# A change to a kernel

A Trainium2 kernel in raw Bass. Each change is traced through the code before it is run; then its result is given, and at the end why.

## The inputs

From the reference program:

~~~python
kernel_name = 'mk_conv_attn_hybrid_d4_conv_nchw512_r4_3b1ea1'
~~~

The reference program's inputs, by name, type and shape:

~~~text
x: float32 [256, 128, 7, 7]
L0_conv_gamma: float32 [128]
L0_conv_beta: float32 [128]
L0_conv_w_qkv: float32 [128, 384]
L0_conv_rel_table: float32 [13, 13, 8]
L0_conv_w_out: float32 [128, 128]
L0_conv_b_out: float32 [128]
L1_conv_gn_scale: float32 [128]
L1_conv_gn_bias: float32 [128]
L1_conv_wq: float32 [128, 128]
L1_conv_bq: float32 [128]
L1_conv_wk: float32 [128, 128]
L1_conv_bk: float32 [128]
L1_conv_wv: float32 [128, 128]
L1_conv_bv: float32 [128]
L1_conv_wp: float32 [128, 128]
L1_conv_bp: float32 [128]
L2_ffn_Wg: float32 [128, 8]
L2_ffn_bg: float32 [8]
L2_ffn_W1: float32 [8, 128, 192]
L2_ffn_b1: float32 [8, 192]
L2_ffn_W2: float32 [8, 192, 128]
L2_ffn_b2: float32 [8, 128]
L3_attn_Wq: float32 [128, 128]
L3_attn_bq: float32 [128]
L3_attn_Wk: float32 [128, 128]
L3_attn_bk: float32 [128]
L3_attn_Wv: float32 [128, 128]
L3_attn_bv: float32 [128]
L3_ffn_Wr: float32 [8, 128]
L3_ffn_br: float32 [8]
L3_ffn_W1: float32 [8, 128, 512]
L3_ffn_b1: float32 [8, 512]
L3_ffn_W2: float32 [8, 512, 128]
L3_ffn_b2: float32 [8, 128]
~~~

## The kernel

This version passes the check below. Parts that the changes do not touch are left out, as marked.

~~~python
from contextlib import ExitStack
import concourse.bass as bass
from concourse import mybir
F32 = mybir.dt.float32
F32R = mybir.dt.float32r
U32 = mybir.dt.uint32
ALU = mybir.AluOpType
ACT = mybir.ActivationFunctionType
AX_X = mybir.AxisListType.X
C = 128
N = 49
IMAGES = 256
GI = 8
T = GI * N
NG = IMAGES // GI
PAIRS = GI // 2
# ... lines 17 to 20 left out
B1 = 64
R = B1 + N
# ... lines 23 to 25 left out
def due(count):
    assert isinstance(count, int) or count.min_val > 0, "a wait that could be for nothing"
    return not isinstance(count, int) or count > 0
def over_groups(eng, body, head=2, tail=2):
    for g in range(head):
        body(g, g % 2)
    with eng.Fori(head // 2, (NG - tail) // 2) as i:
        for j in range(2):
            body(i * 2 + j, j)
    for g in range(NG - tail, NG):
        body(g, g % 2)
def exists(g):
    return not isinstance(g, int) or g < NG
def cols(g):
    return bass.ds(g * T, T) if not isinstance(g, int) else slice(g * T, g * T + T)
# ... lines 41 to 43 left out
    def __init__(self, nc, prefix):
        self.nc, self.prefix, self.held = nc, prefix, []
# ... lines 46 to 60 left out
        def _(sp):
            for dst, src in loads:
                sp.dma_start(dst, src).then_inc(loaded, 16)
            sp.wait_ge(loaded, 16 * len(loads))
def heads_phase(nc, sh, a, kind, x_in):
# ... lines 66 to 69 left out
    SW = HEADS * sum(widths)
    NS = len(scales)
    X, ident, mean_w = sh.X, sh.ident, sh.mean_w
    with ExitStack() as ctx:
        def sb(name, shape, dt=F32):
            return ctx.enter_context(nc.sbuf_tensor(f"{kind}_{name}", shape, dt))
        sem = ctx.enter_context(PhaseSemaphores(nc, kind))
        pj = [ctx.enter_context(nc.psum_tensor(f"{kind}_pj{i}", [C, 512], F32)) for i in range(2)]
        vps = ctx.enter_context(nc.psum_tensor(f"{kind}_vps", [C, 4, C], F32))
        sps = [ctx.enter_context(nc.psum_tensor(f"{kind}_sps{i}", [C, 512], F32)) for i in range(2)]
        ptps = ctx.enter_context(nc.psum_tensor(f"{kind}_ptps", [C, 512], F32))
        ops_ = [ctx.enter_context(nc.psum_tensor(f"{kind}_ops{i}", [C, 512], F32)) for i in range(2)]
# ... lines 82 to 85 left out
        cen = [sb(f"cen{i}", [C, T]) for i in range(2)]
        sq = sb("sq", [C, T])
        rs = sb("rs", [C, T])
        xn = [sb(f"xn{i}", [C, T]) for i in range(2)]
        twice = sb("twice", [C, GI, 2, N])
        qt = [sb(f"qt{i}", [C, T]) for i in range(2)]
        kt = sb("kt", [C, T])
        kbd = [sb(f"kbd{i}", [C, GI, HEADS, N]) for i in range(2)]
        vbd = [sb(f"vbd{i}", [S2, GI, C]) for i in range(2)]
        sc = [sb(f"sc{i}", [R, SW]) for i in range(2)]
        pr = [sb(f"pr{i}", [R, SW]) for i in range(4)]
        mx = [sb(f"mx{i}", [R, NS * HEADS]) for i in range(2)]
        sm = [sb(f"sm{i}", [R, NS * HEADS]) for i in range(2)]
        rc = [sb(f"rc{i}", [R, NS * HEADS]) for i in range(2)]
        pt = [sb(f"pt{i}", [S2, HP * R]) for i in range(2)]
        ot = sb("ot", [C, T])
# ... lines 102 to 109 left out
        wloaded, wready, bmm = sem("weights_loaded"), sem("weights_ready"), sem("bias_products")
        x_loaded = [sem(f"x_loaded{i}") for i in range(2)]
        mean_done, cen_done, sq_done, var_done = sem("mean"), sem("centred"), sem("squared"), sem("variance")
        ln_done, rs_done, xn_done, pos_done = sem("logvar"), sem("rstd"), sem("normed"), sem("positioned")
        q_mm, k_mm, q_done, k_done, kbd_done = sem("q_mm"), sem("k_mm"), sem("q_out"), sem("k_out"), sem("kbd")
        v_mm, v_done, twice_done = sem("v_mm"), sem("v_out"), sem("twice")
        s_mm, add_done, max_done, sub_done, exp_done = sem("s_mm"), sem("biased"), sem("maxed"), sem("shifted"), sem("exped")
        sum_done, rec_done, prob_done, merged = sem("summed"), sem("recip"), sem("probs"), sem("merged")
        t_mm, t_done, pv_mm, o_done, out_mm, res_done = sem("t_mm"), sem("t_out"), sem("pv_mm"), sem("o_out"), sem("out_mm"), sem("residual")
# ... lines 119 to 121 left out
        block = ctx.enter_context(nc.Block())
# ... lines 123 to 152 left out
            def mean(g, j):
                if not exists(g):
                    return
                landed(pe, g, j)
                if due(g):
                    pe.wait_ge(q_done, g)
                pe.matmul(pj[0][:, 0:T], mean_w[:, :], X[:, cols(g)], start=True, stop=True).then_inc(mean_done, 1)
            def var(g, j):
                if not exists(g):
                    return
                pe.wait_ge(sq_done, g + 1)
                pe.wait_ge(cen_done, g + 1)
                pe.matmul(pj[0][:, 0:T], mean_w[:, :], sq[:, :], start=True, stop=True).then_inc(var_done, 1)
# ... lines 166 to 222 left out
            def out(g):
                if not window or (isinstance(g, int) and g < 0):
                    return
                pe.wait_ge(o_done, g + 1)
                pe.wait_ge(k_done, g + 3 if exists(g + 2) else NG)
                if due(g):
                    pe.wait_ge(res_done, g)
                pe.matmul(pj[1][:, 0:T], wo[:, :], ot[:, :], start=True, stop=True).then_inc(out_mm, 1)
# ... lines 231 to 269 left out
        def _(dve):
# ... lines 271 to 377 left out
            def body(g, j):
# ... lines 379 to 396 left out
        def _(pool):
# ... lines 398 to 407 left out
            def probs(n, p):
                pool.wait_ge(rec_done, n + 1)
                for i in range(NS):
                    v = pr[p][:, offs[i]:offs[i] + HEADS * widths[i]].rearrange("q (h k) -> q h k", h=HEADS)
                    last = pool.tensor_tensor(v, v, rc[p % 2][:, i * HEADS:(i + 1) * HEADS][:, :, None].to_broadcast([R, HEADS, widths[i]]),
# ... lines 413 to 423 left out
            def body(g, j):
                for p in range(PAIRS):
                    probs(g * PAIRS + p, p)
                    keys(g + 1, 1 - j, p)
            over_groups(pool, body)
        @block.scalar
        def _(act):
            act.preload_act_table_set(EXP_SET)
            act.wait_ge(wready, 4)
            def square(g, j):
                if not exists(g):
                    return
                act.wait_ge(cen_done, g + 1)
                if due(g):
                    act.wait_ge(var_done, g)
                act.activation(sq[:, :], cen[j][:, :], ACT.Square).then_inc(sq_done, 1)
            def rstd(g, j):
# ... lines 441 to 463 left out
            def expo(g, j, p):
                if not exists(g):
                    return
                n = g * PAIRS + p
                act.wait_ge(sub_done, n + 1)
                if due(n - 3):
                    act.wait_ge(t_mm, n - 3)
                act.activation(pr[p][:, :], sc[p % 2][:, :], ACT.Exp).then_inc(exp_done, 1)
            def turned(n, p):
                if isinstance(n, int) and n < 0:
                    return
                act.wait_ge(t_mm, n + 1)
                if due(n - 1):
                    act.wait_ge(pv_mm, n - 1)
                act.activation(pt[p % 2][:, :], ptps[0:S2, 0:HP * R], ACT.Copy).then_inc(t_done, 1)
            def o_out(g, j):
                if isinstance(g, int) and g < 0:
                    return
                act.wait_ge(pv_mm, (g + 1) * PAIRS)
                if window:
                    if due(g):
                        act.wait_ge(out_mm, g)
                    act.activation(ot[:, :], ops_[j][:, 0:T], ACT.Copy).then_inc(o_done, 1)
                else:
                    if due(g):
                        act.wait_ge(res_done, g)
                    act.activation(ot[:, :], ops_[j][:, 0:T], ACT.Identity, bias=b_use[:, 2:3],
                                   scale=1.0 / NS).then_inc(o_done, 1)
            square(0, 0)
            rstd(0, 0)
            q_out(0, 0)
            square(1, 1)
            rstd(1, 1)
            expo(0, 0, 0)
            def body(g, j):
                for p in range(PAIRS):
# ... lines 500 to 510 stand in the diff
                        square(g + 2, j)
                    if p == 3:
                        rstd(g + 2, j)
# ... lines 514 to 565 stand in the diff
                for dst, src in loads:
                    sp.dma_start(dst, src).then_inc(wloaded, 16)
        @block.tensor
        def _(pe):
            if conv:
                pe.wait_ge(wloaded, 16 * len(loads))
                for m in range(3):
                    last = pe.matmul(sps[:, m:m + 1], w[:, m * C:(m + 1) * C], b_in[:, 5:6], start=(m == 0), stop=True,
                                     skip_group_check=True)
                last.then_inc(bmm, 1)
                pe.wait_ge(wready, 2)
# ... lines 577 to 695 stand in the diff
                dve.tensor_tensor(b_use[:, 0:3], sps[:, 0:3], b_in[:, 0:3], ALU.add).then_inc(wready, 1)
                dve.tensor_scalar(w[:, 0:3 * C], w[:, 0:3 * C], b_in[:, 4:5], None, ALU.mult).then_inc(wready, 1)
# ... lines 698 to 833 stand in the diff
                    act.wait_ge(s_mm, g)
# ... lines 835 to 873 stand in the diff
    with ExitStack() as ctx:
        def sb(name, shape, dt=F32):
            return ctx.enter_context(nc.sbuf_tensor(f"{kind}_{name}", shape, dt))
        def ps(name, shape):
            return ctx.enter_context(nc.psum_tensor(f"{kind}_{name}", shape, F32))
        sem = ctx.enter_context(PhaseSemaphores(nc, kind))
        NT = T // TT
        mean_ps = [ps(f"mean{i}", [C, 512]) for i in range(2)]
        var_ps = [ps(f"var{i}", [C, 512]) for i in range(2)]
        log_ps = [ps(f"log{i}", [TT, 512]) for i in range(2)]
        gt_ps = [ps(f"gt{i}", [C, 512]) for i in range(2)]
        cen = [sb(f"cen{i}", [C, T]) for i in range(2)]
        sq = sb("sq", [C, T])
        rs = [sb(f"rs{i}", [C, T]) for i in range(2)]
        xn = [sb(f"xn{i}", [C, T]) for i in range(2)]
# ... lines 889 to 899 left out
        mean_done, cen_done, sq_done, var_done = sem("mean"), sem("centred"), sem("squared"), sem("variance")
        ln_done, rs_done, xn_done, keep_done = sem("logvar"), sem("rstd"), sem("normed"), sem("kept")
        log_mm, exp_done, gt_mm, hi_done, gt_done = sem("logits"), sem("exped"), sem("turned"), sem("high"), sem("split")
        small = sem("small_steps")
        stored = [sem(f"stored{i}") for i in range(2)]
        STEPS = 11
        block = ctx.enter_context(nc.Block())
        @block.tensor
        def _(pe):
            def mean(g, j):
                if not exists(g):
                    return
                if due(g - 1):
                    pe.wait_ge(cen_done, g - 1)
                pe.matmul(mean_ps[j][:, 0:T], mean_w[:, :], X[:, cols(g)], start=True, stop=True).then_inc(mean_done, 1)
            def var(g, j):
                if not exists(g):
                    return
                pe.wait_ge(sq_done, g + 1)
                if due(g - 1):
                    pe.wait_ge(ln_done, g - 1)
                pe.matmul(var_ps[j][:, 0:T], mean_w[:, :], sq[:, :], start=True, stop=True).then_inc(var_done, 1)
            def logits(g, j):
# ... lines 923 to 925 left out
                for t in range(NT):
                    last = pe.matmul(log_ps[j][:, t * EXPERTS:(t + 1) * EXPERTS], xn[j][:, t * TT:(t + 1) * TT], wg[:, :],
                                     start=True, stop=True, skip_group_check=True)
                last.then_inc(log_mm, 1)
            def turn(g, j):
# ... lines 931 to 935 left out
                for t in range(NT):
                    last = pe.transpose(gt_ps[j][0:EXPERTS, t * TT:(t + 1) * TT], comb[j][:, t, :], ident[0:TT, 0:TT])
# ... lines 938 to 941 left out
            def body(g, j):
                mean(g + 2, j)
                logits(g, j)
                var(g + 1, 1 - j)
                turn(g - 1, 1 - j)
# ... lines 947 to 949 left out
        def _(act):
            act.preload_act_table_set(EXP_SET)
            def square(g, j):
                if not exists(g):
                    return
                act.wait_ge(cen_done, g + 1)
                if due(g):
                    act.wait_ge(var_done, g)
                act.activation(sq[:, :], cen[j][:, :], ACT.Square).then_inc(sq_done, 1)
            def rstd(g, j):
# ... lines 960 to 969 left out
            def body(g, j):
                square(g + 1, 1 - j)
                rstd(g + 1, 1 - j)
                act.wait_ge(xn_done, g + 1)
                act.activation(XN[:, cols(g)], xn[j][:, :], ACT.Copy).then_inc(keep_done, 1)
                act.wait_ge(small, g * STEPS + 4)
                act.activation(ex[j][:, :], gap[j][:, :], ACT.Exp).then_inc(exp_done, 1)
            over_groups(act, body)
        @block.vector
        def _(dve):
            def centre(g, j):
# ... lines 981 to 988 left out
            def norm(g, j):
# ... lines 990 to 1000 left out
            def choose(g, j):
# ... lines 1002 to 1005 left out
                for t in range(NT):
                    last = dve.max(top[:, t, :], lg[:, t, :])
                step(g, 2, last)
                split(g - 1, 1 - j)
                for t in range(NT):
                    last = dve.max_index(idx[:, t, :], top[:, t, :], lg[:, t, :])
# ... lines 1012 to 1041 left out
            def body(g, j):
                norm(g + 1, 1 - j)
                choose(g, j)
                weigh(g, j)
# ... lines 1046 to 1058 left out
def experts_phase(nc, sh, kind, gates_dram, w1, b1, w2, b2, func, out_dram):
    X, XN = sh.X, sh.XN
    F = w1.shape[1]
    NC = F // C
    PIECE = 512
# ... lines 1064 to 1067 left out
    with ExitStack() as ctx:
        def sb(name, shape, dt=F32):
            return ctx.enter_context(nc.sbuf_tensor(f"{kind}_{name}", shape, dt))
        def ps(name, shape):
            return ctx.enter_context(nc.psum_tensor(f"{kind}_{name}", shape, F32))
        sem = ctx.enter_context(PhaseSemaphores(nc, kind))
        hps = [ps(f"hps{i}", [C, 512]) for i in range(4)]
        gps = [ps(f"gps{i}", [C, 512]) for i in range(2)]
        ops_ = [ps(f"ops{i}", [C, 512]) for i in range(2)]
# ... lines 1077 to 1099 left out
        hh_done, h_split, o_mm, res_done, stored = sem("hh"), sem("h_split"), sem("out_mm"), sem("residual"), sem("stored")
        block = ctx.enter_context(nc.Block())
# ... lines 1102 to 1129 left out
            def body(g, j):
                load_gates(g + 2, j)
# ... lines 1132 to 1135 left out
        def _(pe):
# ... lines 1137 to 1179 left out
            def ahead(g, j, k):
                if k + LA < NC:
                    gate(g, j, k + LA)
                    hidden(g, j, k + LA)
                else:
                    gate(g + 1, 1 - j, k + LA - NC)
                    hidden(g + 1, 1 - j, k + LA - NC)
# ... lines 1187 to 1189 left out
            def body(g, j):
                for k in range(NC):
                    ahead(g, j, k)
                    output(g, j, k)
            over_groups(pe, body)
        @block.scalar
        def _(act):
# ... lines 1197 to 1204 left out
            def body(g, j):
# ... lines 1206 to 1222 left out
        def _(pool):
            def body(g, j):
# ... lines 1225 to 1234 left out
        def _(dve):
# ... lines 1236 to 1251 left out
            def residual(g, j):
                if isinstance(g, int) and g < 0:
                    return
                dve.wait_ge(o_mm, (g + 1) * NC)
                dve.tensor_tensor(X[:, cols(g)], ops_[j][:, 0:T], X[:, cols(g)], ALU.add).then_inc(res_done, 1)
# ... lines 1257 to 1260 left out
            dve.tensor_tensor(b2l[:, :], b2r[:, :], b2h[:, :].bitcast(F32), ALU.subtract).then_inc(small_split, 2)
# ... lines 1262 to 1264 left out
            def body(g, j):
                first = isinstance(g, int) and g == 0
                for k in range(NC):
# ... lines 1268 to 1271 left out
                    if on_dve(k):
# ... lines 1273 to 1275 left out
                        dve.tensor_tensor(act_h[k % 4][:, :], act_h[k % 4][:, :], gs[(k // per) % 2][:, :], ALU.mult).then_inc(gated[1], 1)
# ... lines 1277 to 1284 left out
                    dve.wait_ge(hh_done, n + 1)
                    dve.tensor_tensor(hl[k % 4][:, :], act_h[k % 4][:, :], hh[k % 4][:, :].bitcast(F32), ALU.subtract).then_inc(h_split, 1)
                    if k == NC // 2:
                        split_x(g + 1, 1 - j)
                    if k == 1:
                        residual(g - 1, 1 - j)
            over_groups(dve, body)
            residual(NG - 1, 1)
def build(nc, a, out):
    sh = Shared()
    gates = nc.dram_tensor("gates", (NG * 16, T), F32, kind="Internal").ap()
    with ExitStack() as ctx:
# ... lines 1297 to 1303 stand in the diff
        sh.wg2, sh.wg3 = sb("wg2", [C, EXPERTS]), sb("wg3", [C, EXPERTS])
# ... lines 1305 to 1311 stand in the diff
            (sh.bg2[:, :], a["L2_ffn_bg"].to_broadcast([TT, EXPERTS])),
            (sh.bg3[:, :], a["L3_ffn_br"].to_broadcast([TT, EXPERTS]))])
        heads_phase(nc, sh, a, "window", a["x"])
        if PHASES >= 2:
            single_phase(nc, sh, a, "conv")
        if PHASES >= 3:
            single_phase(nc, sh, a, "token")
        if PHASES >= 4:
            with nc.sbuf_tensor("XN2", [C, IMAGES * N], F32) as sh.XN:
                gate_phase(nc, sh, "g2", gates)
                experts_phase(nc, sh, "moe2", gates, a["L2_ffn_W1"], a["L2_ffn_b1"], a["L2_ffn_W2"], a["L2_ffn_b2"], ACT.Gelu, None)
        if PHASES >= 5:
            heads_phase(nc, sh, a, "scales", None)
        if PHASES >= 6:
            with nc.sbuf_tensor("XN3", [C, IMAGES * N], F32) as sh.XN:
                gate_phase(nc, sh, "g3", gates)
                experts_phase(nc, sh, "moe3", gates, a["L3_ffn_W1"], a["L3_ffn_b1"], a["L3_ffn_W2"], a["L3_ffn_b2"],
                              ACT.Gelu_apprx_tanh, out)
        else:
            with nc.semaphore("dbg") as dbg, nc.Block() as block:
                @block.sync
                def _(sp):
                    sp.dma_start(out.rearrange("b c n -> c b n"), sh.X[:, :].rearrange("c (b n) -> c b n", n=N)).then_inc(dbg, 16)
                    sp.wait_ge(dbg, 16)
PHASES = 6
def constants():
    import numpy as np
# ... lines 1339 to 1344 stand in the diff
    one["c_iota8"] = np.tile(np.arange(EXPERTS, dtype=f), (TT, 1))
    inv = f(10000.0) ** (np.arange(0, C, 2, dtype=f) / f(C))
    ang = np.arange(N, dtype=f)[:, None] / inv
    one["c_pos"] = np.ascontiguousarray(np.concatenate([np.sin(ang), np.cos(ang)], -1).T.astype(f))
    one["c_eps5"], one["c_eps6"] = np.full((C, 1), 1e-5, f), np.full((C, 1), 1e-6, f)
    one["c_zeros"] = np.zeros((B1 - N, HEADS * N), f)
    for name, width, spread in (("c_sel2", 192, 1536), ("c_sel3", 128, 1024)):
        row = (np.arange(EXPERTS)[:, None] == np.arange(spread)[None, :] // width).astype(f)
        one[name] = np.concatenate([row, row])
    return one
def layout(inputs):
# ... lines 1356 to 1384 left out
~~~

## The check

Each version is built for the chip and then run in the instruction-level simulator with its race detector on. The run must end, and the outputs must be finite and agree with the reference within bounds. A version can fail by a data race, a semaphore race, a deadlock, NaN or inf, wrong values, a read of memory that it has not written, or a refusal by the build. The simulator fills memory that was never written with NaN and refuses most reads of bytes that still belong to an earlier tile.

## Change 1, to the kernel above

~~~diff
--- before.py
+++ after.py
@@ -500,11 +500,11 @@
                     n = g * PAIRS + p
                     if p == 0:
                         q_out(g + 1, 1 - j)
-                    turned(n - 1, (p - 1) % 4)
                     if p < 3:
                         expo(g, j, p + 1)
                     else:
                         expo(g + 1, 1 - j, 0)
+                    turned(n - 1, (p - 1) % 4)
                     if p == 1:
                         o_out(g - 1, 1 - j)
                     if p == 2:
@@ -514,52 +514,68 @@
             over_groups(act, body)
             turned(NG * PAIRS - 1, 3)
             o_out(NG - 1, 1)
+def over_steps(eng, body, lead, lag=1):
+    for s in range(-lead, 4):
+        body(Step(s, s))
+    with eng.Fori(1, (NG - lead) // 4) as i:
+        for j in range(4):
+            body(Step(i * 4 + j, j))
+    for s in range((NG - lead) // 4 * 4, NG + lag):
+        body(Step(s, s))
+class Step:
+    def __init__(self, g, remainder):
+        self.g, self.r = g, remainder % 4
+    def ahead(self, k):
+        return Step(self.g + k, self.r + k)
+    def exists(self):
+        return not isinstance(self.g, int) or 0 <= self.g < NG
 def single_phase(nc, sh, a, kind):
     conv = kind == "conv"
-    X, ident, mean_w = sh.X, sh.ident, sh.mean_w
+    X, ident = sh.X, sh.ident
+    LEAD = 4
     with ExitStack() as ctx:
         def sb(name, shape, dt=F32):
             return ctx.enter_context(nc.sbuf_tensor(f"{kind}_{name}", shape, dt))
         def ps(name, shape):
             return ctx.enter_context(nc.psum_tensor(f"{kind}_{name}", shape, F32))
         sem = ctx.enter_context(PhaseSemaphores(nc, kind))
-        st = ps("st", [C, 512])
-        pjq, pjk = ps("pjq", [C, 512]), ps("pjk", [C, 512])
-        vps = ps("vps", [C, GI, C])
-        sps, ptps, ops_ = ps("sps", [C, 512]), ps("ptps", [C, 512]), ps("ops", [C, 512])
+        if conv:
+            st, pjq, pjk = ps("st", [C, 512]), ps("pjq", [C, 512]), ps("pjk", [C, 512])
+        else:
+            cps = [ps(f"cen{i}", [C, 512]) for i in range(2)]
+            st = ps("st", [C, 512])
+        vps = ps("vps", [C, 4, C])
+        sps, ptps, ops_ = ps("sps", [C, 512]), ps("ptps", [C, 512]), ps("ops", [C, 2, 512])
         if conv:
             w = sb("w", [C, 4 * C])
             b_in = sb("b_in", [C, 6])
             b_use = sb("b_use", [C, 4])
-            csum = sb("csum", [C, GI])
+            csum, ssum = sb("csum", [C, GI]), sb("ssum", [C, GI])
+            cen = [sb(f"cen{i}", [C, T]) for i in range(2)]
+            qt, kt, ot = sb("qt", [C, T]), sb("kt", [C, T]), sb("ot", [C, T])
             loads = [(w[:, i * C:(i + 1) * C], a[f"L1_conv_{n}"]) for i, n in enumerate(("wq", "wk", "wv", "wp"))]
             loads += [(b_in[:, i:i + 1], a[f"L1_conv_{n}"]) for i, n in enumerate(("bq", "bk", "bv", "bp", "gn_scale", "gn_bias"))]
-            ssum = sb("ssum", [C, GI])
-        cen = [sb(f"cen{i}", [C, T]) for i in range(2)]
         sq = sb("sq", [C, T])
         rs = sb("rs", [C, GI if conv else T])
-        xn = [sb(f"xn{i}", [C, T]) for i in range(2)]
-        qt = sb("qt", [C, T]) if conv else None
-        kt = sb("kt", [C, T]) if conv else None
-        vt = sb("vt", [N, GI, C])
-        sc = sb("sc", [R, PAIRS * N])
-        pr = sb("pr", [R, PAIRS * N])
-        mx, sm, rc = sb("mx", [R, PAIRS]), sb("sm", [R, PAIRS]), sb("rc", [R, PAIRS])
-        pt = sb("pt", [N, PAIRS * R])
-        ot = sb("ot", [C, T]) if conv else None
-        wloaded, wready, bmm = sem("weights_loaded"), sem("weights_ready"), sem("bias_products")
+        xn = [sb(f"xn{i}", [C, GI, B1]) for i in range(2)]
+        vt = [sb(f"vt{i}", [R, 4, C]) for i in range(4)]
+        sc = sb("sc", [R, PAIRS, N])
+        pr = [sb(f"pr{i}", [R, PAIRS, B1]) for i in range(2)]
+        mx, sm = sb("mx", [R, PAIRS]), sb("sm", [R, PAIRS])
+        rc = [sb(f"rc{i}", [R, PAIRS]) for i in range(2)]
+        pt = [sb(f"pt{i}", [C, 2 * R]) for i in range(2)]
+        wloaded, wready, bmm, zeroed = sem("weights_loaded"), sem("weights_ready"), sem("bias_products"), sem("zeroed")
         csum_done, mean_done, cen_done, sq_done, ssum_done = sem("csum"), sem("mean"), sem("centred"), sem("squared"), sem("ssum")
         var_done, ln_done, rs_done, xn_done = sem("variance"), sem("logvar"), sem("rstd"), sem("normed")
         q_mm, k_mm, q_done, k_done, v_mm, v_done = sem("q_mm"), sem("k_mm"), sem("q_out"), sem("k_out"), sem("v_mm"), sem("v_out")
         s_mm, max_done, sub_done, exp_done = sem("s_mm"), sem("maxed"), sem("shifted"), sem("exped")
         sum_done, rec_done, prob_done = sem("summed"), sem("recip"), sem("probs")
         t_mm, t_done, pv_mm, o_done, out_mm, res_done = sem("t_mm"), sem("t_out"), sem("pv_mm"), sem("o_out"), sem("out_mm"), sem("residual")
-        k_ready = k_done if conv else xn_done
-        final_mm = out_mm if conv else pv_mm
-        vt_read = pv_mm
         block = ctx.enter_context(nc.Block())
         def images(ap):
             return ap.rearrange("c (b n) -> c b n", n=N)
+        def mrn(ap):
+            return ap.rearrange("c (m r n) -> c r m n", r=2, n=N)
         if conv:
             @block.sync
             def _(sp):
@@ -577,119 +593,135 @@
                 pe.matmul(sps[:, 3:4], w[:, 3 * C:4 * C], b_use[:, 2:3], start=True, stop=True,
                           skip_group_check=True).then_inc(bmm, 1)
                 pe.wait_ge(wready, 3)
-            def mean(g, j):
-                if not exists(g):
-                    return
-                if due(g):
-                    pe.wait_ge(ln_done, g)
+            pe.wait_ge(zeroed, 4)
+            def mean(at):
+                g = at.g
+                if not at.exists():
+                    return
                 if conv:
+                    if due(g - 1):
+                        pe.wait_ge(ln_done, g - 1)
                     pe.wait_ge(csum_done, g + 1)
                     pe.matmul(st[:, 0:GI], sh.group_w[:, :], csum[:, :], start=True, stop=True).then_inc(mean_done, 1)
                 else:
-                    if not (isinstance(g, int) and g < 2):
-                        if due(g):
-                            pe.wait_ge(xn_done, g)
-                        if due(2 * (g - 1)):
-                            pe.wait_ge(v_done, 2 * (g - 1))
-                        if due(g - 1):
-                            pe.wait_ge(prob_done, g - 1)
-                        if due(g - 2):
-                            pe.wait_ge(t_done, g - 2)
-                    pe.matmul(st[:, 0:T], mean_w[:, :], X[:, cols(g)], start=True, stop=True).then_inc(mean_done, 1)
-            def var(g, j):
-                if not exists(g):
-                    return
-                pe.wait_ge(cen_done, g + 1)
+                    if due(g - 1):
+                        pe.wait_ge(xn_done, g - 1)
+                    pe.matmul(cps[at.r % 2][:, 0:T], sh.centre_w[:, :], X[:, cols(g)], start=True, stop=True).then_inc(mean_done, 1)
+            def var(at):
+                g = at.g
+                if not at.exists():
+                    return
                 if conv:
+                    pe.wait_ge(cen_done, g + 2 if at.ahead(1).exists() else NG)
                     pe.wait_ge(ssum_done, g + 1)
                     pe.matmul(st[:, 0:GI], sh.group_w[:, :], ssum[:, :], start=True, stop=True).then_inc(var_done, 1)
                 else:
                     pe.wait_ge(sq_done, g + 1)
-                    pe.matmul(st[:, 0:T], mean_w[:, :], sq[:, :], start=True, stop=True).then_inc(var_done, 1)
-            def project(g, j):
-                if not exists(g):
-                    return
-                if conv or isinstance(g, int):
+                    if due(g):
+                        pe.wait_ge(ln_done, g)
+                    pe.matmul(st[:, 0:T], sh.mean_w[:, :], sq[:, :], start=True, stop=True).then_inc(var_done, 1)
+            def queries(at):
+                g = at.g
+                if not at.exists() or not conv:
+                    return
+                x = xn[at.r % 2][:, :, 0:N]
+                pe.wait_ge(xn_done, g + 1)
+                if due(g - 2):
+                    pe.wait_ge(res_done, g - 2)
+                if due(g):
+                    pe.wait_ge(q_done, g)
+                pe.matmul(pjq[:, 0:T], w[:, 0:C], x, start=True, stop=True).then_inc(q_mm, 1)
+                if due(g):
+                    pe.wait_ge(k_done, g)
+                pe.matmul(pjk[:, 0:T], w[:, C:2 * C], x, start=True, stop=True).then_inc(k_mm, 1)
+            def tokens(at):
+                g = at.g
+                if not at.exists():
+                    return
+                x = xn[at.r % 2]
+                pe.wait_ge(xn_done, g + 1)
+                if due(g):
+                    pe.wait_ge(v_done, g)
+                for mq in range(4):
+                    if conv:
+                        for r, m in ((0, B1), (1, N)):
+                            last = pe.matmul(vps[B1 * r:B1 * r + m, mq, :], x[:, 2 * mq + r, 0:m], w[:, 2 * C:3 * C],
+                                             start=True, stop=True, skip_group_check=True)
+                    else:
+                        last = pe.transpose(vps[:, mq, :], x[:, 2 * mq:2 * mq + 2, :].rearrange("c b n -> c (b n)"), ident[:, :])
+                last.then_inc(v_mm, 1)
+            def scores(at):
+                g = at.g
+                if not at.exists():
+                    return
+                if conv:
+                    pe.wait_ge(k_done, g + 1)
+                else:
                     pe.wait_ge(xn_done, g + 1)
-                    if due(2 * g):
-                        pe.wait_ge(v_done, 2 * g)
-                if conv:
-                    if due(g - 1):
-                        pe.wait_ge(res_done, g - 1)
-                    if due(g):
-                        pe.wait_ge(prob_done, g)
-                    if due(g - 1):
-                        pe.wait_ge(t_done, g - 1)
-                    pe.matmul(pjq[:, 0:T], w[:, 0:C], xn[j][:, :], start=True, stop=True).then_inc(q_mm, 1)
-                    if due(g):
-                        pe.wait_ge(k_done, g)
-                    pe.matmul(pjk[:, 0:T], w[:, C:2 * C], xn[j][:, :], start=True, stop=True).then_inc(k_mm, 1)
-                for b in range(GI):
-                    a = b * N
-                    if conv:
-                        last = pe.matmul(vps[0:N, b, :], xn[j][:, a:a + N], w[:, 2 * C:3 * C], start=True, stop=True,
+                if due(g):
+                    pe.wait_ge(sub_done, g)
+                for p in range(PAIRS):
+                    for m, rows in ((0, B1), (1, N)):
+                        b = 4 * m + p
+                        if conv:
+                            q, k = qt[:, b * N:b * N + rows], kt[:, b * N:b * N + N]
+                        else:
+                            q, k = xn[at.r % 2][:, b, 0:rows], xn[at.r % 2][:, b, 0:N]
+                        last = pe.matmul(sps[B1 * m:B1 * m + rows, p * N:(p + 1) * N], q, k, start=True, stop=True,
                                          skip_group_check=True)
-                    else:
-                        last = pe.transpose(vps[0:N, b, :], xn[j][:, a:a + N], ident[:, :])
-                    if b % 4 == 3:
-                        last.then_inc(v_mm, 1)
-            def scores(g, j):
-                if not exists(g):
-                    return
-                pe.wait_ge(k_ready, g + 1)
-                if conv:
-                    pe.wait_ge(q_done, g + 1)
-                if due(g):
-                    pe.wait_ge(sub_done, g)
-                q, k = (qt, kt) if conv else (xn[j], xn[j])
-                for p in range(PAIRS):
-                    for im, m in ((0, B1), (1, N)):
-                        a = (2 * p + im) * N
-                        last = pe.matmul(sps[B1 * im:B1 * im + m, p * N:(p + 1) * N], q[:, a:a + m], k[:, a:a + N],
-                                         start=True, stop=True, skip_group_check=True)
                 last.then_inc(s_mm, 1)
-            def turn(g):
-                if isinstance(g, int):
-                    pe.wait_ge(prob_done, g + 1)
-                    if due(g):
-                        pe.wait_ge(t_done, g)
-                for p in range(PAIRS):
-                    last = pe.transpose(ptps[0:N, p * R:(p + 1) * R], pr[:, p * N:(p + 1) * N], ident[0:R, 0:R])
+            def turn(at):
+                g = at.g
+                if not at.exists():
+                    return
+                pe.wait_ge(prob_done, g + 1)
+                if due(g):
+                    pe.wait_ge(t_done, g)
+                for q in range(2):
+                    last = pe.transpose(ptps[:, q * R:(q + 1) * R], pr[at.r % 2][:, 2 * q:2 * q + 2, :].rearrange("t p k -> t (p k)"),
+                                        ident[0:R, 0:R])
                 last.then_inc(t_mm, 1)
-            def values(g):
+            def values(at):
+                g = at.g
+                if not at.exists():
+                    return
                 pe.wait_ge(t_done, g + 1)
-                pe.wait_ge(v_done, 2 * g + 2)
+                pe.wait_ge(v_done, g + 1)
                 if due(g):
                     pe.wait_ge(o_done if conv else res_done, g)
-                for b in range(GI):
-                    last = pe.matmul(ops_[:, b * N:(b + 1) * N], vt[:, b, :], pt[:, (b // 2) * R + B1 * (b % 2):(b // 2) * R + B1 * (b % 2) + N],
-                                     start=True, stop=True, skip_group_check=True)
+                for m in range(2):
+                    for q in range(2):
+                        for r in range(2):
+                            rows = slice(B1 * r, B1 * r + N)
+                            last = pe.matmul(ops_[:, r, (2 * m + q) * N:(2 * m + q + 1) * N], vt[at.r][rows, 2 * m + q, :],
+                                             pt[at.r % 2][rows, q * R + B1 * m:q * R + B1 * m + N],
+                                             start=True, stop=True, skip_group_check=True)
                 last.then_inc(pv_mm, 1)
-            def out(g):
-                if not conv:
+            def out(at):
+                g = at.g
+                if not at.exists() or not conv:
                     return
                 pe.wait_ge(o_done, g + 1)
-                pe.wait_ge(q_done, g + 2 if exists(g + 1) else NG)
+                pe.wait_ge(q_done, g + 4 if at.ahead(3).exists() else NG)
                 if due(g):
                     pe.wait_ge(res_done, g)
                 pe.matmul(pjq[:, 0:T], w[:, 3 * C:4 * C], ot[:, :], start=True, stop=True).then_inc(out_mm, 1)
-            mean(0, 0)
-            var(0, 0)
-            project(0, 0)
-            mean(1, 1)
-            scores(0, 0)
-            var(1, 1)
-            def body(g, j):
-                mean(g + 2, j)
-                project(g + 1, 1 - j)
-                turn(g)
-                scores(g + 1, 1 - j)
-                values(g)
-                var(g + 2, j)
-                out(g)
-            over_groups(pe, body)
+            def body(s):
+                scores(s.ahead(1))
+                values(s.ahead(-1))
+                turn(s)
+                mean(s.ahead(4))
+                queries(s.ahead(2))
+                tokens(s.ahead(2))
+                var(s.ahead(3))
+                out(s.ahead(-1))
+            over_steps(pe, body, LEAD)
         @block.vector
         def _(dve):
+            for i in range(2):
+                dve.memset(xn[i][:, :, :], 0.0).then_inc(zeroed, 1)
+                dve.memset(pr[i][:, :, :], 0.0).then_inc(zeroed, 1)
+            dve.wait_ge(zeroed, 4)
             if conv:
                 dve.wait_ge(wloaded, 16 * len(loads))
                 dve.wait_ge(bmm, 1)
@@ -698,136 +730,141 @@
                 dve.wait_ge(bmm, 2)
                 dve.tensor_tensor(b_use[:, 3:4], sps[:, 3:4], b_in[:, 3:4], ALU.add).then_inc(wready, 1)
                 dve.tensor_scalar(b_use[:, 0:1], b_use[:, 0:1], C ** -0.5, None, ALU.mult).then_inc(wready, 1)
-            def sums(g, j):
-                if not exists(g) or not conv:
+            def sums(at):
+                g = at.g
+                if not at.exists() or not conv:
                     return
                 if due(g):
                     dve.wait_ge(mean_done, g)
                 dve.tensor_reduce(csum[:, :], images(X[:, cols(g)]), AX_X, ALU.add).then_inc(csum_done, 1)
-            def centre(g, j):
-                if not exists(g):
+            def centre(at):
+                g = at.g
+                if not at.exists() or not conv:
                     return
                 dve.wait_ge(mean_done, g + 1)
                 if due(g - 1):
                     dve.wait_ge(sq_done, g - 1)
-                if due(g - 1):
                     dve.wait_ge(xn_done, g - 1)
-                if conv:
-                    dve.tensor_tensor(images(cen[j][:, :]), images(X[:, cols(g)]), st[:, 0:GI][:, :, None].to_broadcast([C, GI, N]),
-                                      ALU.subtract).then_inc(cen_done, 1)
-                else:
-                    dve.tensor_tensor(cen[j][:, :], X[:, cols(g)], st[:, 0:T], ALU.subtract).then_inc(cen_done, 1)
-            def squares(g, j):
-                if not exists(g) or not conv:
+                dve.tensor_tensor(images(cen[at.r % 2][:, :]), images(X[:, cols(g)]), st[:, 0:GI][:, :, None].to_broadcast([C, GI, N]),
+                                  ALU.subtract).then_inc(cen_done, 1)
+            def squares(at):
+                g = at.g
+                if not at.exists() or not conv:
                     return
                 dve.wait_ge(sq_done, g + 1)
                 if due(g):
                     dve.wait_ge(var_done, g)
                 dve.tensor_reduce(ssum[:, :], images(sq[:, :]), AX_X, ALU.add).then_inc(ssum_done, 1)
-            def norm(g, j):
-                if not exists(g):
+            def norm(at):
+                g, x = at.g, xn[at.r % 2][:, :, 0:N]
+                if not at.exists():
                     return
                 dve.wait_ge(rs_done, g + 1)
-                if due(2 * g - 2):
-                    dve.wait_ge(v_mm, 2 * g - 2)
-                if due(g - 1):
-                    dve.wait_ge(s_mm, g - 1)
+                if due(g - 1):
+                    dve.wait_ge(v_mm, g - 1)
+                    dve.wait_ge(k_mm if conv else s_mm, g - 1)
                 if conv:
-                    dve.tensor_tensor(images(xn[j][:, :]), images(cen[j][:, :]), rs[:, :][:, :, None].to_broadcast([C, GI, N]),
+                    dve.tensor_tensor(x, images(cen[at.r % 2][:, :]), rs[:, :][:, :, None].to_broadcast([C, GI, N]),
                                       ALU.mult).then_inc(xn_done, 1)
                 else:
-                    dve.tensor_tensor(xn[j][:, :], cen[j][:, :], rs[:, :], ALU.mult).then_inc(xn_done, 1)
-            def v_out(g, j):
-                if not exists(g):
-                    return
-                if due(g):
-                    dve.wait_ge(vt_read, g)
-                for half in range(2):
-                    dve.wait_ge(v_mm, 2 * g + half + 1)
-                    dve.tensor_copy(vt[:, 4 * half:4 * half + 4, :], vps[0:N, 4 * half:4 * half + 4, :]).then_inc(v_done, 1)
-            def pairs(ap):
-                return ap.rearrange("q (p k) -> q p k", k=N)
-            def shift(g, j):
-                if not exists(g):
-                    return
+                    dve.tensor_tensor(x, images(cps[at.r % 2][:, 0:T]), images(rs[:, :]), ALU.mult).then_inc(xn_done, 1)
+            def v_out(at):
+                g = at.g
+                if not at.exists():
+                    return
+                dve.wait_ge(v_mm, g + 1)
+                if due(g - 3):
+                    dve.wait_ge(pv_mm, g - 3)
+                dve.tensor_copy(vt[at.r][:, :, :], vps[0:R, :, :]).then_inc(v_done, 1)
+            def shift(at):
+                g = at.g
+                if not at.exists():
+                    return
+                s3 = sps[0:R, 0:PAIRS * N].rearrange("t (p k) -> t p k", k=N)
                 dve.wait_ge(s_mm, g + 1)
                 if due(g):
                     dve.wait_ge(sub_done, g)
-                dve.tensor_reduce(mx[:, :], pairs(sps[0:R, 0:PAIRS * N]), AX_X, ALU.max).then_inc(max_done, 1)
+                dve.tensor_reduce(mx[:, :], s3, AX_X, ALU.max).then_inc(max_done, 1)
                 dve.wait_ge(max_done, g + 1)
                 if due(g):
                     dve.wait_ge(exp_done, g)
-                dve.tensor_tensor(pairs(sc[:, :]), pairs(sps[0:R, 0:PAIRS * N]), mx[:, :][:, :, None].to_broadcast([R, PAIRS, N]),
-                                  ALU.subtract).then_inc(sub_done, 1)
-            def probs(g, j):
-                if not exists(g):
+                dve.tensor_tensor(sc[:, :, :], s3, mx[:, :][:, :, None].to_broadcast([R, PAIRS, N]), ALU.subtract).then_inc(sub_done, 1)
+            def total(at):
+                g = at.g
+                if not at.exists():
                     return
                 dve.wait_ge(exp_done, g + 1)
                 if due(g):
                     dve.wait_ge(rec_done, g)
-                dve.tensor_reduce(sm[:, :], pairs(pr[:, :]), AX_X, ALU.add).then_inc(sum_done, 1)
+                dve.tensor_reduce(sm[:, :], pr[at.r % 2][:, :, 0:N], AX_X, ALU.add).then_inc(sum_done, 1)
                 dve.wait_ge(sum_done, g + 1)
-                if due(g):
-                    dve.wait_ge(prob_done, g)
-                dve.reciprocal(rc[:, :], sm[:, :]).then_inc(rec_done, 1)
-                dve.wait_ge(rec_done, g + 1)
-                dve.tensor_tensor(pairs(pr[:, :]), pairs(pr[:, :]), rc[:, :][:, :, None].to_broadcast([R, PAIRS, N]),
-                                  ALU.mult).then_inc(prob_done, 1)
-            def residual(g):
-                dve.wait_ge(final_mm, g + 1)
+                if due(g - 1):
+                    dve.wait_ge(prob_done, g - 1)
+                dve.reciprocal(rc[at.r % 2][:, :], sm[:, :]).then_inc(rec_done, 1)
+            def residual(at):
+                g = at.g
+                if not at.exists():
+                    return
+                dve.wait_ge(out_mm if conv else pv_mm, g + 1)
                 if conv:
                     dve.scalar_tensor_tensor(out=X[:, cols(g)], in0=pjq[:, 0:T], scalar=b_use[:, 3:4], in1=X[:, cols(g)],
                                              op0=ALU.add, op1=ALU.add).then_inc(res_done, 1)
                 else:
-                    dve.tensor_tensor(X[:, cols(g)], ops_[:, 0:T], X[:, cols(g)], ALU.add).then_inc(res_done, 1)
-            sums(0, 0)
-            centre(0, 0)
-            squares(0, 0)
-            norm(0, 0)
-            sums(1, 1)
-            centre(1, 1)
-            v_out(0, 0)
-            squares(1, 1)
-            shift(0, 0)
-            norm(1, 1)
-            probs(0, 0)
-            sums(2, 0)
-            def body(g, j):
-                centre(g + 2, j)
-                shift(g + 1, 1 - j)
-                squares(g + 2, j)
-                v_out(g + 1, 1 - j)
-                probs(g + 1, 1 - j)
-                norm(g + 2, j)
-                residual(g)
-                sums(g + 3, 1 - j)
-            over_groups(dve, body, tail=4)
+                    dve.tensor_tensor(mrn(X[:, cols(g)]), ops_[:, :, 0:4 * N].rearrange("c r (m n) -> c r m n", n=N),
+                                      mrn(X[:, cols(g)]), ALU.add).then_inc(res_done, 1)
+            def body(s):
+                sums(s.ahead(4))
+                shift(s.ahead(1))
+                squares(s.ahead(3))
+                centre(s.ahead(4))
+                if not conv:
+                    residual(s.ahead(-1))
+                v_out(s.ahead(2))
+                total(s.ahead(1))
+                norm(s.ahead(3))
+                if conv:
+                    residual(s.ahead(-1))
+            over_steps(dve, body, LEAD)
             dve.wait_ge(res_done, NG)
+        @block.gpsimd
+        def _(pool):
+            def body(s):
+                at = s.ahead(1)
+                if not at.exists():
+                    return
+                p = pr[at.r % 2][:, :, 0:N]
+                pool.wait_ge(rec_done, at.g + 1)
+                pool.tensor_tensor(p, p, rc[at.r % 2][:, :][:, :, None].to_broadcast([R, PAIRS, N]), ALU.mult).then_inc(prob_done, 1)
+            over_steps(pool, body, LEAD)
         @block.scalar
         def _(act):
             act.preload_act_table_set(EXP_SET)
+            act.wait_ge(zeroed, 4)
             if conv:
                 act.wait_ge(wready, 4)
-            def square(g, j):
-                if not exists(g):
-                    return
-                act.wait_ge(cen_done, g + 1)
+            def square(at):
+                g = at.g
+                if not at.exists():
+                    return
+                act.wait_ge(cen_done if conv else mean_done, g + 1)
                 if due(g):
                     act.wait_ge(ssum_done if conv else var_done, g)
-                act.activation(sq[:, :], cen[j][:, :], ACT.Square).then_inc(sq_done, 1)
-            def rstd(g, j):
-                if not exists(g):
-                    return
+                src = cen[at.r % 2][:, :] if conv else cps[at.r % 2][:, 0:T]
+                act.activation(sq[:, :], src, ACT.Square).then_inc(sq_done, 1)
+            def rstd(at):
+                g = at.g
+                if not at.exists():
+                    return
+                width, eps = (GI, sh.eps6) if conv else (T, sh.eps5)
                 act.wait_ge(var_done, g + 1)
                 if due(g):
                     act.wait_ge(xn_done, g)
-                width = GI if conv else T
-                eps = sh.eps6 if conv else sh.eps5
                 act.activation(rs[:, :], st[:, 0:width], ACT.Ln, bias=eps[:, 0:1]).then_inc(ln_done, 1)
                 act.wait_ge(ln_done, g + 1)
                 act.activation(rs[:, :], rs[:, :], ACT.Exp, scale=-0.5).then_inc(rs_done, 1)
-            def qk_out(g, j):
-                if not exists(g) or not conv:
+            def qk_out(at):
+                g = at.g
+                if not at.exists() or not conv:
                     return
                 act.wait_ge(q_mm, g + 1)
                 if due(g):
@@ -835,39 +872,38 @@
                 act.activation(qt[:, :], pjq[:, 0:T], ACT.Identity, bias=b_use[:, 0:1], scale=C ** -0.5).then_inc(q_done, 1)
                 act.wait_ge(k_mm, g + 1)
                 act.activation(kt[:, :], pjk[:, 0:T], ACT.Identity, bias=b_use[:, 1:2]).then_inc(k_done, 1)
-            def expo(g, j):
-                if not exists(g):
+            def expo(at):
+                g = at.g
+                if not at.exists():
                     return
                 act.wait_ge(sub_done, g + 1)
-                if due(g):
-                    act.wait_ge(t_mm, g)
-                act.activation(pr[:, :], sc[:, :], ACT.Exp).then_inc(exp_done, 1)
-            def turned(g):
+                if due(g - 1):
+                    act.wait_ge(t_mm, g - 1)
+                act.activation(pr[at.r % 2][:, :, 0:N], sc[:, :, :], ACT.Exp).then_inc(exp_done, 1)
+            def turned(at):
+                g = at.g
+                if not at.exists():
+                    return
                 act.wait_ge(t_mm, g + 1)
-                if due(g):
-                    act.wait_ge(pv_mm, g)
-                act.activation(pt[:, :], ptps[0:N, 0:PAIRS * R], ACT.Copy).then_inc(t_done, 1)
-            def o_out(g):
-                if not conv:
+                if due(g - 1):
+                    act.wait_ge(pv_mm, g - 1)
+                act.activation(pt[at.r % 2][:, :], ptps[:, 0:2 * R], ACT.Copy).then_inc(t_done, 1)
+            def o_out(at):
+                g = at.g
+                if not at.exists() or not conv:
                     return
                 act.wait_ge(pv_mm, g + 1)
                 if due(g):
                     act.wait_ge(out_mm, g)
-                act.activation(ot[:, :], ops_[:, 0:T], ACT.Copy).then_inc(o_done, 1)
-            square(0, 0)
-            rstd(0, 0)
-            qk_out(0, 0)
-            square(1, 1)
-            expo(0, 0)
-            rstd(1, 1)
-            def body(g, j):
-                square(g + 2, j)
-                qk_out(g + 1, 1 - j)
-                turned(g)
-                expo(g + 1, 1 - j)
-                o_out(g)
-                rstd(g + 2, j)
-            over_groups(act, body)
+                act.activation(mrn(ot[:, :]), ops_[:, :, 0:4 * N].rearrange("c r (m n) -> c r m n", n=N), ACT.Copy).then_inc(o_done, 1)
+            def body(s):
+                o_out(s.ahead(-1))
+                expo(s.ahead(1))
+                turned(s)
+                square(s.ahead(4))
+                qk_out(s.ahead(2))
+                rstd(s.ahead(3))
+            over_steps(act, body, LEAD)
 def gate_phase(nc, sh, kind, gates_dram):
     X, XN, ident, mean_w = sh.X, sh.XN, sh.ident, sh.mean_w
     wg, bg = (sh.wg2, sh.bg2) if kind == "g2" else (sh.wg3, sh.bg3)
@@ -1297,7 +1333,8 @@
         def sb(name, shape):
             return ctx.enter_context(nc.sbuf_tensor(name, shape, F32))
         sh.X = sb("X", [C, IMAGES * N])
-        sh.ident, sh.mean_w, sh.group_w = sb("ident", [C, C]), sb("mean_w", [C, C]), sb("group_w", [C, C])
+        sh.ident, sh.group_w = sb("ident", [C, C]), sb("group_w", [C, C])
+        sh.mean_w, sh.centre_w = sb("mean_w", [C, C]), sb("centre_w", [C, C])
         sh.kmask, sh.vmask = sb("kmask", [C, HEADS]), sb("vmask", [S2, C])
         sh.iota8, sh.pos = sb("iota8", [TT, EXPERTS]), sb("pos", [C, N])
         sh.eps5, sh.eps6 = sb("eps5", [C, 1]), sb("eps6", [C, 1])
@@ -1305,7 +1342,7 @@
         sh.bg2, sh.bg3 = sb("bg2", [TT, EXPERTS]), sb("bg3", [TT, EXPERTS])
         sh.sel_dram = {"moe2": a["c_sel2"], "moe3": a["c_sel3"]}
         load_constants(nc, [
-            (sh.ident[:, :], a["c_ident"]), (sh.mean_w[:, :], a["c_mean_w"]), (sh.group_w[:, :], a["c_group_w"]),
+            (sh.ident[:, :], a["c_ident"]), (sh.mean_w[:, :], a["c_mean_w"]), (sh.centre_w[:, :], a["c_centre_w"]), (sh.group_w[:, :], a["c_group_w"]),
             (sh.kmask[:, :], a["c_kmask"]), (sh.vmask[:, :], a["c_vmask"]), (sh.iota8[:, :], a["c_iota8"]),
             (sh.pos[:, :], a["c_pos"]), (sh.eps5[:, :], a["c_eps5"]), (sh.eps6[:, :], a["c_eps6"]),
             (sh.wg2[:, :], a["L2_ffn_Wg"]), (sh.wg3[:, :], a["L3_ffn_Wr"]),
@@ -1339,6 +1376,7 @@
     f = np.float32
     c = np.arange(C)
     one = {"c_ident": np.eye(C, dtype=f), "c_mean_w": np.full((C, C), 1.0 / C, f)}
+    one["c_centre_w"] = one["c_ident"] - one["c_mean_w"]
     one["c_group_w"] = np.where(c[:, None] // 4 == c[None, :] // 4, f(1.0 / (4 * N)), f(0)).astype(f)
     one["c_kmask"] = (c[:, None] // HD == np.arange(HEADS)[None, :]).astype(f)
     one["c_vmask"] = (np.arange(S2)[:, None] // N == c[None, :] // HD % 2).astype(f)
~~~

### Trace

1. Inventory of the hunks, in order.
- heads ACT body: `turned(n - 1, ...)` moves below `expo`; touches `pr`, `pt`, `ptps`.
- `over_steps` and `Step` are new: step numbers s with shifted group indices.
- `single_phase` allocation: `ops_` becomes two banks, `vps` `[C, 4, C]`, token gets two `cps`; `xn` and `pr` are padded to 64; `vt` has four copies, `pt`, `pr` and `rc` two; new semaphore `zeroed`.
- PE body: new order, `queries`, `tokens`, new waits.
- DVE: memsets, `total`, `norm` from `cps`; probabilities move to gpsimd.
- ACT: new order, strided outputs.
- `build`/constants: `centre_w` is allocated, loaded and filled.

2. heads reorder. `expo` for pair n+1 needs `sub_done` n+2 and `t_mm` n-2; `turned` for n-1 needs `t_mm` n. Could `sub_done` n+2 depend on `turned(n-1)`? The scores and shift order on PE and DVE is left out, so this stays undecided and the verdict does not rest on it.

3. Loop bounds. NG = 32 and LEAD = 4. The head runs s = -4..3, the Fori i = 1..6 gives s = 4..27, and the tail runs s = 28..32. In the Fori the largest index is 27+4 = 31 and the smallest is 4-1 = 3, so `exists()` returning True for a symbolic g is right. `due(g - 3)` in `v_out` has minimum 6-3 = 3, above zero.

4. PSUM space. Conv: `st`, `pjq`, `pjk`, `vps` (4*128*4 = 2048 bytes, one bank), `sps`, `ptps`, and `ops_` two, making 8. Token: `cps` two, `st`, `vps`, `sps`, `ptps`, `ops_` two, also 8. The Trainium skill gives 8 banks, so both fit exactly.

5. Padding and written bytes. `x[:, 2 * mq + r, 0:m]` with m = 64 reads columns 49..63 of `xn`. The DVE memsets write them and `pe.wait_ge(zeroed, 4)` orders them. Conv scores read `qt[:, b * N:b * N + 64]` for b up to 3, ending at 147+64 = 211 of 392. For m = 1, b = 7 ends at 392. `sps` rows 0..63 and 64..112 are all written before the read of `sps[0:R]`.

6. Operands. In `values`, `vt` and `pt` both use partitions 0..48 or 64..112, so the row groups agree, and the two values of r write different banks of `ops_`. The gpsimd multiply touches `pr` and `rc`, both SBUF. `centre_w` is loaded under that name by `load_constants`, from a constant defined as ident minus mean.

7. Conv `st` at the start. PE issues mean(0) at s = -4, then mean(1) at s = -3. Does mean(1) overwrite `st` while centre(0) reads it? `due(g - 1)` is due(0), false, so only `csum_done` 2 is waited for. DVE issues centre(0) at s = -4 and sums(1) at s = -3, and the skill describes VectorE as strict FIFO, the next op not starting until the pipe empties. sums(1) completing therefore follows centre(0). Later, mean(s+4) waits `ln_done` s+3, which covers var(s+2), the previous writer; and var(s+3) waits `cen_done` s+5, covering the read of mean(s+4).

8. The `pjq` bank in conv is shared by `queries` and `out`. The body calls `queries(s.ahead(2))` in the middle and `out(s.ahead(-1))` last. Inside `queries`: `if due(g - 2): pe.wait_ge(res_done, g - 2)`. With g = s+2 this waits for `res_done` >= s. `res_done` rises once per group in `residual`, so a value of s means residuals 0..s-1 are complete.
Is out(s-1) already issued at that point? Its only call site is the last line of step s, after `queries(s+2)`.

9. Run by hand on PE:
- s = -2: queries(0), due(-2) false.
- s = -1: queries(1), due(-1) false.
- s = 0: queries(2), due(0) false; `out(-1)` returns because -1 does not exist.
- s = 1: scores(2), values(0), turn(1), mean(5), then queries(3): due(1) true, so `pe.wait_ge(res_done, 1)`.

The first `res_done` increment comes from residual(0), which does `dve.wait_ge(out_mm if conv else pv_mm, g + 1)`, that is `out_mm` >= 1. `out_mm` is incremented only by `out`. out(0) is called at s = 1, behind the blocked wait in the same PE program order. PE waits for DVE, and DVE waits for a matmul that PE has not reached.

10. Could anything else free it? DVE holds residual(0) at step 1 on `out_mm` 1, and no other line in the phase increments `res_done` or `out_mm`. A PE wait stands in the instruction stream, and the reordering the skill grants PE is only the pull-ahead of weight loads, not of a later matmul. The removed version waited `res_done` g in `project(g + 1)`, which ran after `out(g - 1)` of the preceding trip, so there the count was reachable. Here the count is one too high for the place of `out`. The cycle does not depend on timing.

11. Token phase, briefly. `queries` and `out` return at once. values(s-1) waits `res_done` s-1, covering residuals 0..s-2, and residual(s-2) runs at the DVE's preceding step. `mean` waits `xn_done` g-1 = s+3, met by norm(s+2) at the preceding DVE step. No cycle appears there, but conv runs first.

12. Weighing. The cycle in the conv phase at s = 1 is certain on every schedule: queries(3) needs residual(0), residual(0) needs out(0), and out(0) stands behind queries(3) on PE. No certain fault in the printed lines is met before it; the unseen heads ordering of step 2 would, if bad, most likely also be a hang. The forecast is a deadlock.

Verdict before the run: it deadlocks (chance of passing: 3 in 100).

### Result

The version deadlocked.

~~~text
DeadlockException: Deadlock detected!
simulate(): machine quiescent with 9 timeline(s) still parked — deadlock:
  Core 0: DVE waits for PE, PE waits for DVE.
  The program has branches, so an instruction said to be still to come may never run.
  Core 0: DVE is stuck at I-2703 (TensorCopy, kernel.py:778): conv_v_mm (Sem117) is 3 and must be >= 4. PE I-2104 (Matmult, kernel.py:648) would add 1, but comes 11 instructions after I-2091, where PE is stuck; 8 more instructions would add to it.
  Core 0: PE is stuck at I-2091 (EventSemaphore, just before kernel.py:633): conv_residual (Sem131) is 0 and must be >= 1. DVE I-2715 (TensorScalarPtr, kernel.py:810) would add 1, but comes 7 instructions after I-2703, where DVE is stuck; 11 more instructions would add to it.
  Core 0: SP is stuck at I-3374 (EventSemaphore, just after kernel.py:583): barrier_Pool_Activation_PE_DVE_SP_release (Sem97) is 0 and must be >= 1. PL I-3377 (EventSemaphore, just before kernel.py:53) would add 4, but comes 21 instructions after I-3038, where PL is stuck; 13 more instructions would add to it.
  Core 0: ACT is stuck at I-3143 (EventSemaphore, just before kernel.py:872): conv_q_mm (Sem113) is 3 and must be >= 4. PE I-2092 (Matmult, kernel.py:633) would add 1, but comes 1 instruction after I-2091, where PE is stuck; 8 more instructions 
~~~

## Trying a fix

Step 9 found this fault: PE parks in `queries(3)` with `conv_residual` 0 of 1. DVE parks earlier than that step says, at `v_out(3)` (`conv_v_mm` 3 of 4), before `residual(0)`. The repair must count only residuals of an already issued `out`: `g - 3`.

~~~diff
--- before.py
+++ after.py
@@ -627,6 +627,6 @@
                 x = xn[at.r % 2][:, :, 0:N]
                 pe.wait_ge(xn_done, g + 1)
-                if due(g - 2):
-                    pe.wait_ge(res_done, g - 2)
+                if due(g - 3):
+                    pe.wait_ge(res_done, g - 3)
                 if due(g):
                     pe.wait_ge(q_done, g)
~~~

At step s, `queries(s + 2)` then waits for `res_done` s-1, whose last increment is `residual(s - 2)`, fed by `out(s - 2)` of the preceding step. That is the last use of `pjq` by `out`, so the read stays guarded. In the loop `g - 3` is at least 3, so `due` holds. The rest of the conv cycle closes by hand; the token and later phases, not yet run, are the remaining risk. Chance of passing: 88 in 100.

The patched version passed the check.

The run confirms the cause in the simulator; the patched version was not run on a chip. The patch cures the fault and gives up no part of the change. Moving `out` ahead of `queries` would not do: `v_out(s.ahead(2))` still precedes `residual(s.ahead(-1))` and needs `tokens`, behind the wait. "earlier than that step says" names the wrong step: the claim "DVE holds residual(0)" is step 10's.

## Why change 1 failed

The deciding rule comes from the code and the message: a wait may not need, directly or through another engine, an increment that stands behind it in its own engine's program order. Step 10 shows how the removed `project` kept to it.

A chip would likely hang too (not run): the waits and program order are the kernel's own, and the Trainium skill lists unsatisfiable semaphore waits as a cause of hangs.

The trace in hindsight. Steps 8 and 9 decided it, naming the exact wait that parks PE.

Step 10 is false in "DVE holds residual(0) at step 1 on `out_mm` 1": DVE parks earlier, at `v_out(3)`. Step 9's pair is a real second cycle, but not the one the message names.

Step 7 leans on "the next op not starting until the pipe empties"; the Trainium skill's VectorE page says a next op that is not held starts earlier.

Step 2 stayed undecided for lack of the left-out lines. The result settles it for the simulator: the run got past the window heads phase into conv, and the patched version, with the same reorder, passes. That pass also settles step 11's token phase there.

To carry over. When a software pipeline shifts group indices, check for each wait that no increment which the awaited count needs, nor anything that must come before that increment on any engine, stands behind the wait in the waiting engine's own order. For a PSUM bank shared by two matmuls, count only the releases whose writer has already been issued.
